# A change to a kernel

A Trainium2 kernel in raw Bass. Each change is traced through the code before it is run; then its result is given, and at the end why.

## The inputs

The reference program's inputs, by name, type and shape:

~~~text
L0_attn_x: float32 [8, 256, 128]
L0_attn_W_in: float32 [256, 128]
L0_attn_W_conv: float32 [128, 1, 4]
L0_attn_b_conv: float32 [128]
L0_attn_W_xproj: float32 [32, 128]
L0_attn_W_dt: float32 [128, 128]
L0_attn_b_dt: float32 [128]
L0_attn_A_log: float32 [128, 16]
L0_attn_ln_gamma: float32 [128]
L0_attn_ln_beta: float32 [128]
L0_attn_W_out: float32 [128, 128]
L0_attn_b_out: float32 [128]
L0_ffn_gate_w: float32 [8, 128]
L0_ffn_gate_up_w: float32 [8, 1024, 128]
L0_ffn_down_w: float32 [8, 128, 512]
~~~

## The kernel

This version passes the check below. Parts that the changes do not touch are left out, as marked.

~~~python
from contextlib import ExitStack
import concourse.bass as bass
from concourse import mybir
ALU = mybir.AluOpType
ACT = mybir.ActivationFunctionType
AX = mybir.AxisListType
F32 = mybir.dt.float32
F32R = mybir.dt.float32r
BF16 = mybir.dt.bfloat16
I32 = mybir.dt.int32
I16 = mybir.dt.int16
U32 = mybir.dt.uint32
P = 128
B, L, D = 8, 256, 128
T = B * L
C = T // P
GROUPS, GC = 4, C // 4
GT = GC * P
E, F, TOPK = 8, 512, 2
FC = F // P
J = TOPK * C
NT = (T * TOPK - E) // P + E
RING = 6
UNROLL = 6
HEAD, TAIL = 6, 3
LOOPS = (NT - TAIL - HEAD) // UNROLL
TURN_AHEAD, DOWN_AFTER = 2, 2
# ... lines 28 to 33 stand in the diff
WCOLS = GU + FC * D
N = 16
TAPS = 4
PAD = TAPS
BLEN = L + PAD
EPS = 1e-5
BC_PARTS = 3
BCR = BC_PARTS * 2 * N
IN_BANK, DECAY_BANK = 2, 4
Z_BANK = 4, 5, 6, 7
DT_BANK, BC_BANK = 6, 7
Y_AFTER = 2
PE_BC_AT, ACT_HI_AT, DVE_LO_AT, PE_DT_AT = 2, 5, 7, 5
ACT_ABS_AT, ACT_RELU_AT, ACT_EXP_AT, ACT_LN_AT = 8, 9, 9, 11
POOL_DELTA_AT, POOL_GATE_AT = 11, 12
ACT_BT_AT, PE_U_AT, ACT_U_AT = 10, 12, 15
Y_BANK = (0, 1, 0, 6)
ROUTER_BANK = 7
ROWS_FROM, ROWS_STEPS = 4, 8
TURN_BANK = 0
LOGITS_BANK = 2
CENTRED_BANK = 6
RAW_AT, HIT_AT, RANK_AT, OTHERS_AT = (7, 2 * C * E), (7, 3 * C * E), (6, 0), (6, C * E)
FAR = -3e38
START_BANK = 7
PIECES = (((0, 0, 2), (0, 2, 4), (1, 0, 4), (2, 0, 4), (3, 0, 4)),
# ... lines 60 to 63 left out
PREFIX_BANK = 1
# ... lines 65 to 76 left out
K_BLOCK = K_TILES + NT * JQ // 2
K_TILE = K_BLOCK + J // 2
K_P = K_TILE + NT
K_SEL = K_P + 1
K_ORDER = K_SEL + 2 * N
K_COLS = K_ORDER + E
# ... lines 83 to 88 left out
assert HEAD + LOOPS * UNROLL == NT - TAIL and UNROLL % RING == 0 and UNROLL % 6 == 0
# ... lines 90 to 99 left out
def tile_steps(engine, step):
    for i in range(HEAD):
        step(i, i % UNROLL, lambda k: (i + k) // RING)
    with engine.Fori(0, LOOPS) as m:
        for u in range(UNROLL):
            step(m * UNROLL + (HEAD + u), (HEAD + u) % UNROLL,
                 lambda k: m * (UNROLL // RING) + (HEAD + u + k) // RING)
    for i in range(NT - TAIL, NT):
        step(i, i % UNROLL, lambda k: (i + k) // RING)
# ... lines 109 to 118 left out
def macaron_block(nc, x_in, experts_in, consts_in, vectors_in, mats_in, out):
    with ExitStack() as ctx:
        def sb(name, shape, dt=F32):
            return ctx.enter_context(nc.sbuf_tensor(name, shape, dt))
        def sem(name):
            return ctx.enter_context(nc.semaphore(name))
        xn_dram = [nc.dram_tensor(f"xn_rows_{l}", (T, D), F32).ap() for l in range(2)]
        c_dram = nc.dram_tensor("c_rows", (GROUPS * N, GT), F32).ap()
        y_dram = [nc.dram_tensor(f"expert_rows_{l}", (TOPK * T, D), F32).ap() for l in range(2)]
        ps = ctx.enter_context(nc.psum_tensor("ps", [P, 8, 512], F32))
        consts = sb("consts", [P, K_COLS])
        vectors = sb("vectors", [P, V_COLS])
        mats = sb("mats", [P, M_COLS])
        ident = consts[:, K_IDENT:K_IDENT + P]
        tri_b = consts[:, K_TRI:K_IOTA].bitcast(BF16)
# ... lines 134 to 159 left out
        xn = sb("xn", [P, C, D])
        xnT = sb("xnT", [P, B, BLEN])
        stats = sb("stats", [P, C, 6])
        mv = sb("mv", [P, C, 2])
        var_e = sb("var_e", [P, C])
        rstd = sb("rstd", [P, C])
        yrstd = sb("yrstd", [P, C])
        var_y = sb("var_y", [P, C])
        shift = sb("shift", [P, C])
        neg_mean = sb("neg_mean", [P, C])
        shared = sb("shared", [P, 8 * GT])
        at_best = sb("at_best", [P, C, E])
        place = sb("place", [P, C, E])
        first = sb("first", [P, C])
        second_lg = sb("second_lg", [P, C, E])
        top = sb("top", [P, TOPK, C, E])
        picked = sb("picked", [P, C + 1, E], BF16)
        prod = sb("prod", [P, TOPK, C, E])
        best = sb("best", [P, TOPK, C])
        ldiff_raw = sb("ldiff_raw", [P, C])
        ldiff = sb("ldiff", [P, C])
        e2 = sb("e2", [P, C])
        den = sb("den", [P, C])
        half_w = sb("half_w", [P, TOPK, C])
        in_order = sb("in_order", [P, 3, C])
# ... lines 185 to 193 stand in the diff
        tile_end = sb("tile_end", [P, E])
        base = sb("base", [P, E])
        slot = sb("slot", [P, C, E])
        slot_of = sb("slot_of", [P, TOPK, C], I16)
        slot_i = sb("slot_i", [P, J], I16)
        slot_row = sb("slot_row", [P, J], I16)
        slot_tile = sb("slot_tile", [P, J], I16)
        JP = J // GROUPS
        PAIRS, PAIRS_G = J // JQ, JP // JQ
        iota_x = consts[:, K_IOTA:K_TILES].bitcast(BF16).rearrange("p (r j) -> p r j", j=JQ)
        tile_x = consts[:, K_TILES:K_BLOCK].bitcast(BF16).rearrange("p (t j) -> p t j", j=JQ)
        block_b = consts[:, K_BLOCK:K_TILE].bitcast(BF16)
        at_row, at_tile = 0, GROUPS * JP * P // 2
        at_ids = at_tile + J * NT // 2
        in_row = shared[:, at_row:at_tile].bitcast(BF16).rearrange("p (a r j) -> p a r j", a=PAIRS, j=JQ)
        in_tile = shared[:, at_tile:at_ids].bitcast(BF16).rearrange("p (a t j) -> p a t j", a=PAIRS, t=NT)
        ids_rhs = shared[:, at_ids:at_ids + J * NT].bitcast(BF16).rearrange(
            "p (v a t j) -> p v a t j", v=2, a=PAIRS, t=NT)
        put_f = sb("put_f", [P, NT])
        put_i = sb("put_i", [P, NT], I32)
        get_i = sb("get_i", [P, NT], I32)
        le_end = sb("le_end", [P, NT, E])
        exp_f = sb("exp_f", [P, NT])
        weights_i = sb("weights_i", [P, NT], I32)
        xg = sb("xg", [P, RING, D])
# ... lines 219 to 221 left out
        ysb = sb("ysb", [P, RING, D])
        ids = sb("ids", [P, NT])
        gate = sb("gate", [P, T])
# ... lines 225 to 234 left out
        bc = sb("bc", [BC_ROWS, T], F32R)
        c_sb = sb("c_sb", [BCR, T])
        bt = sb("bt", [P, 2, GC, N])
        ut = sb("ut", [P, 2, GC, D])
        scaled = sb("scaled", [P, 2, GC, D])
# ... lines 240 to 242 left out
        out_scaled = shared[:, 0:4 * GT].rearrange("p (q t) -> p q t", q=GROUPS)
        bx, hs = [rings[:, 0], rings[:, 1], gelu[:, 0], gelu[:, 1]], rings[:, 2:6]
        consts_in_s, vectors_in_s, mats_in_s = sem("consts_loaded"), sem("vectors_loaded"), sem("mats_loaded")
        consts_rest_s = sem("consts_rest_loaded")
        x_loaded = [sem(f"x_loaded_{g}") for g in range(GROUPS)]
        w_loaded, down_loaded = sem("w_loaded"), sem("down_loaded")
        dve_order, act_order, pool_order = sem("dve_order"), sem("act_order"), sem("pool_order")
        consts_ready = sem("consts_ready")
        setup_mm, setup_copied = sem("setup_mm"), sem("setup_copied")
        xnT_padded = sem("xnT_padded")
        var_ready, rstd_ready, shift_ready = sem("var_ready"), sem("rstd_ready"), sem("shift_ready")
        xn_ready = sem("xn_ready")
        xn_turned, xnT_ready = sem("xn_turned"), sem("xnT_ready")
        xn_stored = [sem(f"xn_stored_{g}") for g in range(GROUPS)]
        gate_centred, centred_copied = sem("gate_centred"), sem("centred_copied")
        logits_ready, ldiff_ready, e2_ready = sem("logits_ready"), sem("ldiff_ready"), sem("e2_ready")
        half_w_ready = sem("half_w_ready")
        picked_ready, prefix_ready = sem("picked_ready"), sem("prefix_ready")
        onehot_ready, onehot_used = sem("onehot_ready"), sem("onehot_used")
        in_tile_ready, rows_ready = sem("in_tile_ready"), sem("rows_ready")
        index_ready, experts_ready = sem("index_ready"), sem("experts_ready")
        gathered = [sem(f"gathered_{r}") for r in range(RING)]
        scattered = [sem(f"scattered_{r}") for r in range(RING)]
        x_turned, xT_ready = sem("x_turned"), sem("xT_ready")
        w_gate_ready, w_up_ready = sem("w_gate_ready"), sem("w_up_ready")
        gate_done, gelu_done = sem("gate_done"), sem("gelu_done")
# ... lines 269 to 275 stand in the diff
            sem("bc_made"), sem("dt_made"), sem("dt_read"), sem("exp_done"), sem("log_done"))
        bc_hi_done, bc_ready = sem("bc_hi_done"), sem("bc_ready")
        cb_added, decay_padded = sem("cb_added"), sem("decay_padded")
        delta_ready, dg_ready = sem("delta_ready"), sem("dg_ready")
        b_spread, decay_ready, sb_decay_ready = sem("b_spread"), sem("decay_ready"), sem("sb_decay_ready")
        sb_decay_padded = sem("sb_decay_padded")
        c_copied, c_stored, c_loaded = sem("c_copied"), sem("c_stored"), [sem(f"c_loaded_{r}") for r in range(C_RING)]
        bt_made, bt_copied, u_turned, u_copied = sem("bt_made"), sem("bt_copied"), sem("u_turned"), sem("u_copied")
        scaled_ready, scaled_turned = sem("scaled_ready"), sem("scaled_turned")
        bx_ready, h_ready, hc_ready, hc_summed = sem("bx_ready"), sem("h_ready"), sem("hc_ready"), sem("hc_summed")
        yT_ready, y_turned, out_done, out_added = sem("yT_ready"), sem("y_turned"), sem("out_done"), sem("out_added")
        router_mm, router_copied = sem("router_mm"), sem("router_copied")
        rows_made, out_rows_made = sem("rows_made"), sem("out_rows_made")
        out_scaled_s = sem("out_scaled")
        yvar_ready, yrstd_ready = sem("yvar_ready"), sem("yrstd_ready")
        stored = sem("stored")
        def spread(ap, axis, shape):
            return ap.unsqueeze(axis).to_broadcast(shape)
        def batch_pair(q):
            return xnT[:, 2 * q:2 * q + 2, PAD:BLEN]
        def y_bank(q):
            if isinstance(q, int):
                return ps[:, 7 - q % 2, :]
            return ps[:, bass.ds(q + 5, 1), :].rearrange("p o t -> p (o t)")
        def next_bank(q):
            if isinstance(q, int):
# ... lines 302 to 307 left out
        def grp(g):
            return slice(g * GC, (g + 1) * GC)
# ... lines 310 to 315 left out
        def _(sp):
            def store_c(q):
                sp.wait_ge(c_copied, q + 1)
                sp.dma_start(c_dram[q * N:(q + 1) * N], c_sb[BCR - N:BCR, group_cols(q)]).then_inc(c_stored, 16)
            def c_rows():
                store_c(0)
                for q in range(GROUPS):
                    sp.wait_ge(c_stored, 16 * (q + 1))
                    for n in range(N):
                        k = q * N + n
                        if n == C_STORE_AT and q + 1 < GROUPS:
                            store_c(q + 1)
                        if k == C_RING - 2:
                            sp.wait_ge(gate_ready, GROUPS)
                        if k >= C_RING:
                            sp.wait_ge(hc_ready, k - C_RING + 1)
                        sp.dma_start(c_row[k % C_RING], c_dram[k:k + 1].to_broadcast([P, GT])
                                     ).then_inc(c_loaded[k % C_RING], 16)
            sp.dma_start(consts[:, 0:K_FIRST], consts_in[:, 0:K_FIRST]).then_inc(consts_in_s, 16)
            for g in range(GROUPS):
                sp.dma_start(x[:, grp(g), :], x_in[:, grp(g), :]).then_inc(x_loaded[g], 16)
            sp.dma_start(consts[:, K_FIRST:K_COLS], consts_in[:, K_FIRST:K_COLS]).then_inc(consts_rest_s, 16)
            for e in range(E):
                sp.dma_start(w_gate_up[:, e, :], experts_in[:, e, 0:GU]).then_inc(w_loaded, 16)
            for l in range(2):
                rows = xn_dram[l].rearrange("(p c) d -> p c d", p=P)
                y_rows = y_dram[l].rearrange("(p k c) d -> p k c d", k=TOPK, p=P)
                for g in range(GROUPS):
                    wait_normalised(sp, 2 * l, g)
                    sp.dma_start(rows[:, grp(g), :], xn[:, grp(g), :]).then_inc(xn_stored[g], 16)
                if l == 0:
                    sp.dma_start(w_down[:], experts_in[:, :, GU:WCOLS]).then_inc(down_loaded, 16)
# ... lines 348 to 363 stand in the diff
                    c_rows()
# ... lines 365 to 370 stand in the diff
            order = [0]
            def chain(ins):
                order[0] += 1
                ins.then_inc(pool_order, 1)
                pool.wait_ge(pool_order, order[0])
            pool.memset(ones_b[:], 1.0)
            pool.memset(ones_f[:], 1.0)
            pool.memset(picked[:, C, :], 0.0)
            pool.memset(neg_one[:], -1.0)
            pool.memset(below[:], 0.0)
            pool.memset(eps[:], EPS)
            pool.memset(xnT[:, :, 0:PAD], 0.0).then_inc(xnT_padded, 1)
            pool.memset(sb_decay[:, :, 0:GT:L], 0.0).then_inc(sb_decay_padded, 1)
            chain(pool.memset(neg_half[:], -0.5))
            def rsqrt(s, g, groups=1):
                v = slice(g * GC, (g + groups) * GC)
                pool.wait_ge(var_ready, s * GROUPS + g + groups)
                pool.tensor_tensor(rstd[:, v], var_e[:, v], neg_half[:, v], ALU.pow).then_inc(rstd_ready, groups)
            def mean_shift(s, g, groups=1):
                v = slice(g * GC, (g + groups) * GC)
                pool.wait_ge(rstd_ready, s * GROUPS + g + groups)
                pool.tensor_tensor(shift[:, v], neg_mean[:, v], rstd[:, v], ALU.mult).then_inc(shift_ready, groups)
            def rsqrt_y(g):
                v = grp(g)
                pool.wait_ge(yvar_ready, g + 1)
                pool.tensor_tensor(yrstd[:, v], var_y[:, v], neg_half[:, v], ALU.pow).then_inc(yrstd_ready, 1)
            def add_output(q):
                pool.wait_ge(out_scaled_s, q + 1)
                pool.tensor_tensor(x[:, grp(q), :].rearrange("p c d -> p (c d)"),
                                   x[:, grp(q), :].rearrange("p c d -> p (c d)"), out_scaled[:, q],
                                   ALU.add).then_inc(out_added, 1)
            def ffn(l):
                t0 = l * NT
                def get(t):
                    r = t % RING
                    if t >= RING:
                        pool.wait_ge(x_turned, t0 + t - RING + 1)
                    pool.indirect_dma_start(
                        out=xg[:, r, :], out_offset=None, in_=xn_dram[l],
                        in_offset=bass.IndirectOffsetOnAxis(ap=get_i[:, t:t + 1].bitcast(U32), axis=0),
                        bounds_check=T - 1, oob_is_err=False).then_inc(gathered[r], 16)
                def put(t):
                    pool.wait_ge(y_ready, t0 + t + 1)
                    pool.indirect_dma_start(
                        out=y_dram[l], in_=ysb[:, t % RING, :], in_offset=None,
                        out_offset=bass.IndirectOffsetOnAxis(ap=put_i[:, t:t + 1].bitcast(U32), axis=0),
                        bounds_check=TOPK * T - 1, oob_is_err=False).then_inc(scattered[t % RING], 16)
# ... lines 418 to 420 left out
                for t in range(RING):
                    get(t)
                for t in range(RING, NT + PUT_AFTER):
# ... lines 424 to 427 left out
            def mamba():
# ... lines 429 to 434 left out
                pool.tensor_tensor(x[:], x[:], spread(out_c[:], 1, [P, C, D]), ALU.add).then_inc(cb_added, 1)
                pool.wait_ge(cb_added, 1)
                def add_delta(q):
                    pool.tensor_tensor(delta[:, group_cols(q)], delta[:, group_cols(q)], soft, ALU.add
# ... lines 439 to 480 left out
        def _(act):
# ... lines 482 to 486 left out
            def normalise(s, g):
                act.wait_ge(shift_ready, (GROUPS if s else 0) + g + 1)
                if s:
                    act.wait_ge(xn_stored[g], 16)
                for c in range(g * GC, (g + 1) * GC):
                    i = nc.scalar.activation(xn[:, c, :], x[:, c, :], ACT.Identity, bias=shift[:, c:c + 1],
                                             scale=rstd[:, c:c + 1])
                i.then_inc(xn_ready, 1)
            def scale_output(q):
                act.wait_ge(yrstd_ready, q + 1)
                act.wait_ge(out_done, q + 1)
                for c in range(GC):
                    i = nc.scalar.activation(out_scaled[:, q, c * P:(c + 1) * P], ps[:, 2 + q, c * P:(c + 1) * P],
                                             ACT.Copy, scale=yrstd[:, q * GC + c:q * GC + c + 1])
                i.then_inc(out_scaled_s, 1)
            def load_table(function, i):
                nc.scalar.activation(table_use[:, i:i + 1], consts[:, 0:1], function)
            def row_ids(l):
                act.wait_ge(in_tile_ready, l + 1)
                nc.scalar.activation(ids_rhs[:, 1], in_tile[:], ACT.Copy, scale=consts[:, K_P:K_P + 1]).then_inc(rows_ready, 1)
# ... lines 507 to 509 left out
            def ffn(l):
# ... lines 511 to 518 left out
                def gate_weights(t, slot):
                    at = act.snap(act_expert[slot % UNROLL], min_val=0, max_val=E - 1) * GU
# ... lines 521 to 547 left out
            def mamba():
# ... lines 549 to 558 left out
                def copy_bt(q, bank):
# ... lines 560 to 562 left out
                    nc.scalar.copy(bt[:, q % 2].rearrange("p c n -> p (c n)"), bank[:, 0:GC * N]).then_inc(bt_copied, 1)
# ... lines 564 to 607 left out
                def scale_u(q, n):
# ... lines 609 to 612 left out
                    for c in range(GC):
# ... lines 614 to 671 left out
            for g in range(GROUPS):
                normalise(0, g)
# ... lines 674 to 686 left out
            for g in range(GROUPS - 1):
                normalise(2, g)
            row_ids(1)
            normalise(2, GROUPS - 1)
# ... lines 691 to 693 left out
        def _(pe):
# ... lines 695 to 697 left out
            def turn_group(s, g):
# ... lines 699 to 705 left out
                for c in range(GC):
                    t = pe.transpose(ps[:, TURN_BANK + g % 2, c * P:(c + 1) * P], rows[:, g * GC + c, :], ident)
                t.then_inc(xn_turned, 1)
            flat_down = w_down[:].rearrange("p e w -> p (e w)")
            def centre_gate():
                pe.matmul(ps[:, CENTRED_BANK, 0:E], consts[:, K_CENTRE:K_CENTRE + P], consts[:, K_GATE:K_GATE + E],
                          start=True, stop=True).then_inc(gate_centred, 1)
            def logits(l, g):
                pe.wait_ge(xnT_ready, 2 * l * GROUPS + g + 1)
                for c in range(GC):
                    at = 2 * g + c // 2, PAD + (c % 2) * P
                    m = pe.matmul(ps[:, LOGITS_BANK, (g * GC + c) * E:(g * GC + c + 1) * E],
# ... lines 718 to 737 left out
            def setup():
# ... lines 739 to 742 left out
                pe.matmul(ps[:, SETUP_BANK[1], 0:P], consts[:, K_CENTRE:K_CENTRE + P], out_g[:],
# ... lines 744 to 746 left out
            def ffn(l):
                t0 = l * NT
                def turn_x(t, slot, n):
                    r = slot % RING
                    pe.wait_ge(gathered[r], (l * PER_SLOT[r] + n + 1) * 16)
# ... lines 752 to 783 left out
                def weights_at(slot, width):
                    return pe.snap(weights_reg[slot % UNROLL], min_val=0, max_val=E - 1) * width
# ... lines 786 to 807 left out
            def mamba():
# ... lines 809 to 847 left out
                def turned_b(q, bank):
                    for c in range(GC):
# ... lines 850 to 852 left out
                def turn_u(q):
                    pe.wait_ge(dg_ready, q + 1)
                    for c in range(GC):
# ... lines 856 to 874 left out
                def turn_scaled(q, n):
                    pe.wait_ge(scaled_ready, turned_before(q, n) + 1)
                    pe.wait_ge(h_ready, q * N + n - 3)
                    for c in range(GC):
# ... lines 879 to 939 left out
                def y_rows(q):
                    pe.wait_ge(yT_ready, q + 1)
                    for c in range(GC):
                        m = pe.transpose(ps[:, Y_BANK[q], c * P:(c + 1) * P], y_chunk(q, c), ident)
                    m.then_inc(y_turned, 1)
                def through_w_out(q):
                    for c in range(GC):
# ... lines 947 to 954 left out
                def through_out_gate(q):
                    for c in range(q * GC, (q + 1) * GC):
                        m = pe.matmul(ps[:, ROUTER_BANK, (C + c) * E:(C + c + 1) * E], y_chunk(q, c % GC), out_gate[:, 0:E],
# ... lines 958 to 1014 left out
        def _(dve):
            order = [0]
            def chain(ins):
                order[0] += 1
                ins.then_inc(dve_order, 1)
                dve.wait_ge(dve_order, order[0])
            def statistics(rows, g, ready_sem, var=var_e, negate=False):
                for c in range(GC):
                    i = dve.bn_stats(stats[:, g * GC + c, :], rows(c))
                chain(i)
                for c in range(GC):
                    i = dve.bn_aggr(mv[:, g * GC + c, :], stats[:, g * GC + c, :])
                chain(i)
                if negate:
                    dve.tensor_tensor(neg_mean[:, grp(g)], mv[:, grp(g), 0], neg_one[:, grp(g)], ALU.mult)
                dve.tensor_tensor(var[:, grp(g)], mv[:, grp(g), 1], eps[:, grp(g)], ALU.add).then_inc(ready_sem, 1)
            def input_statistics(g, negate=False):
                statistics(lambda c: x[:, g * GC + c, :], g, var_ready, negate=negate)
            def normalise(s, g):
                dve.wait_ge(rstd_ready, s * GROUPS + g + 1)
                if s:
                    dve.wait_ge(xn_stored[g], 16)
                for c in range(g * GC, (g + 1) * GC):
                    i = dve.tensor_scalar(xn[:, c, :], x[:, c, :], mv[:, c, 0:1], rstd[:, c:c + 1],
                                          ALU.subtract, ALU.mult)
                i.then_inc(xn_ready, 1)
            def route(l):
# ... lines 1042 to 1045 left out
                def take(rows, k):
                    chain(dve.tensor_reduce(best[:, k], rows, AX.X, ALU.max))
                    chain(dve.tensor_tensor(hit, rows, spread(best[:, k], 2, shape), ALU.is_equal))
                    chain(dve.tensor_tensor(rank, hit, spread(consts[:, K_ORDER:K_ORDER + E], 1, shape), ALU.mult))
                    chain(dve.tensor_reduce(first[:], rank, AX.X, ALU.min))
                    chain(dve.tensor_tensor(top[:, k], rank, spread(first[:], 2, shape), ALU.is_equal))
                dve.wait_ge(logits_ready, GROUPS)
                take(rows, 0)
                chain(dve.scalar_tensor_tensor(out=others, in0=top[:, 0], scalar=FAR, in1=rows,
                                               op0=ALU.mult, op1=ALU.add))
                take(others, 1)
                dve.tensor_tensor(picked[:, 0:C, :], top[:, 0], top[:, 1], ALU.add).then_inc(picked_ready, 1)
# ... lines 1058 to 1062 left out
                counts = ps[:, PREFIX_BANK, C * E:(C + 1) * E]
                with nc.allow_low_precision(reason="whole numbers up to 5000"):
                    chain(dve.tensor_scalar(ntile[:], counts, float(P - 1), None, ALU.add))
                chain(dve.tensor_scalar(ntile[:], ntile[:], -P, None, ALU.bitwise_and))
                chain(dve.tensor_tensor_scan(tile_end[:], ones_f[:], ntile[:], 0.0, ALU.mult, ALU.add))
                chain(dve.tensor_tensor(base[:], tile_end[:], ntile[:], ALU.subtract))
                chain(dve.tensor_tensor(slot[:], spread(base[:], 1, [P, C, E]),
                                        ps[:, PREFIX_BANK, 0:C * E].rearrange("p (c e) -> p c e", e=E), ALU.add))
                chain(dve.tensor_tensor(prod[:], top[:], spread(slot[:], 1, [P, TOPK, C, E]), ALU.mult))
                with nc.allow_low_precision(reason="one term of the sum is not 0, and it is a whole number"):
                    chain(dve.tensor_reduce(slot_of[:], prod[:], AX.X, ALU.add))
                dve.tensor_tensor(slot_i[:, 0:C], slot_of[:, 0], slot_of[:, 1], ALU.min)
                chain(dve.tensor_tensor(slot_i[:, C:J], slot_of[:, 0], slot_of[:, 1], ALU.max))
                dve.tensor_scalar(slot_row[:], slot_i[:], P - 1, None, ALU.bitwise_and)
                chain(dve.tensor_scalar(slot_tile[:], slot_i[:], -P, None, ALU.bitwise_and))
# ... lines 1078 to 1085 left out
                dve.tensor_tensor(ids_rhs[:, 0], in_tile[:], blocks(block_b, NT), ALU.mult)
                for g in range(GROUPS):
                    dve.tensor_tensor(in_row[:, g * PAIRS_G:(g + 1) * PAIRS_G], spread(iota_x, 1, [P, PAIRS_G, P, JQ]),
                                      blocks(slot_row[:, g * JP:(g + 1) * JP], P), ALU.is_equal).then_inc(onehot_ready, 1)
                dve.wait_ge(rstd_ready, (2 * l + 1) * GROUPS)
                dve.tensor_tensor(ldiff[:], ldiff_raw[:], rstd[:], ALU.mult).then_inc(ldiff_ready, 1)
                chain(dve.tensor_tensor(le_end[:], spread(consts[:, K_TILE:K_TILE + NT], 2, [P, NT, E]),
                                        spread(tile_end[:], 1, [P, NT, E]), ALU.is_ge))
                dve.wait_ge(onehot_used, (l + 1) * GROUPS)
                chain(dve.tensor_scalar(put_f[:], ps[:, 4, NT:2 * NT], float(J), float(J * P), ALU.mult, ALU.add))
                chain(dve.tensor_tensor(put_i[:], put_f[:], ps[:, 4, 0:NT], ALU.add))
                dve.tensor_scalar(get_p[:], put_i[:], 1, T - C, ALU.logical_shift_right, ALU.bitwise_and)
                chain(dve.tensor_scalar(get_c[:], put_i[:], C - 1, None, ALU.bitwise_and))
                dve.tensor_tensor(get_i[:], get_p[:], get_c[:], ALU.add).then_inc(index_ready, 1)
                chain(dve.tensor_reduce(exp_f[:], le_end[:], AX.X, ALU.add))
                dve.tensor_scalar(weights_i[:], exp_f[:], float(E - 1), None, ALU.min).then_inc(experts_ready, 1)
            def second_weights(l):
                dve.wait_ge(e2_ready, l + 1)
                for i, relation in enumerate((ALU.is_lt, ALU.is_gt, ALU.is_lt)):
                    dve.tensor_tensor(in_order[:, i], slot_of[:, 0], slot_of[:, 1], relation)
                chain(dve.tensor_scalar(den[:], e2[:], 1.0, None, ALU.add))
                chain(dve.reciprocal(den[:], den[:]))
                dve.tensor_scalar(half_w[:, 0], den[:], 0.5, None, ALU.mult)
                chain(dve.tensor_tensor(half_w[:, 1], den[:], e2[:], ALU.mult))
                chain(dve.tensor_scalar(half_w[:, 1], half_w[:, 1], 0.5, None, ALU.mult))
                dve.tensor_tensor(straight[:], in_order[:, 0:TOPK], half_w[:], ALU.mult)
# ... lines 1112 to 1124 stand in the diff
                dve.wait_ge(vectors_in_s, 16)
                for k in range(TAPS):
                    dve.tensor_scalar(conv_rows[:, k, :], mats[:, M_INX:M_INX + D], vectors[:, V_CONV + k:V_CONV + k + 1],
                                      None, ALU.mult)
                dve.tensor_scalar(out_g[:], mats[:, M_OUT:M_OUT + D], vectors[:, V_GAMMA:V_GAMMA + 1], None, ALU.mult)
                dve.tensor_copy(beta_b[:], vectors[:, V_BETA:V_BETA + 1].to_broadcast([P, P])).then_inc(consts_ready, 1)
            def output_constant():
                dve.wait_ge(setup_mm, 3)
                dve.tensor_tensor(out_c[:], ps[:, SETUP_BANK[2], 0:P], mats[:, M_BOUT:M_BOUT + D], ALU.add
                                  ).then_inc(setup_copied, 1)
            def ffn(l):
                t0 = l * NT
                def read_expert(t, slot):
                    dve.reg_load(dve_expert[slot % UNROLL], weights_i[0:1, bass.ds(t, 1)])
                def up_weights(t, slot):
                    at = dve.snap(dve_expert[slot % UNROLL], min_val=0, max_val=E - 1) * GU
                    if past(t0 + t - W_SLOTS + 1):
                        dve.wait_ge(up_done, t0 + t - W_SLOTS + 1)
                    dve.wait_ge(w_loaded, 16 * E)
                    dve.tensor_copy(w_now[:, slot % W_SLOTS, F:GU], flat_gate_up[:, bass.ds(at + F, F)]).then_inc(w_up_ready, 1)
                def h_act(t, slot):
                    dve.wait_ge(up_done, t0 + t + 1)
                    if past(t0 + t - H_SLOTS + 1):
                        dve.wait_ge(down_done, t0 + t - H_SLOTS + 1)
                    for i, half in enumerate(HALVES):
                        dve.wait_ge(gelu_done, 2 * (t0 + t) + i + 1)
                        dve.tensor_tensor(hact[:, slot % H_SLOTS, half], ps[:, UP_BANK[slot % 2], half],
                                          gelu[:, slot % 2, half], ALU.mult).then_inc(hact_done, 1)
                def y_copy(t, slot, n):
                    r = slot % RING
                    dve.wait_ge(down_done, t0 + t + 1)
                    if past(l * PER_SLOT[r] + n):
                        dve.wait_ge(scattered[r], (l * PER_SLOT[r] + n) * 16)
                    dve.tensor_copy(ysb[:, r, :], ps[:, RESULT_BANK[slot % 2], 0:D]).then_inc(y_ready, 1)
                def step(i, slot, rounds):
                    if within(i + TURN_AHEAD + 1):
                        read_expert(i + TURN_AHEAD + 1, slot + TURN_AHEAD + 1)
                    h_act(i, slot)
                    for lag in lags_of_step(i):
                        y_copy(i - lag, slot - lag, rounds(-lag))
                    if within(i + TURN_AHEAD):
                        up_weights(i + TURN_AHEAD, slot + TURN_AHEAD)
                    if l == 0 and isinstance(i, int) and i == NT - TAIL:
                        setup()
                dve.wait_ge(experts_ready, l + 1)
                for t in range(TURN_AHEAD + 1):
# ... lines 1171 to 1190 stand in the diff
                    m = dve.scalar_tensor_tensor(out=x[:, at, :], in0=hi_rows[g][:, c, :], scalar=row_w[:, 1, at:at + 1],
                                                 in1=x[:, at, :], op0=ALU.mult, op1=ALU.add)
                m.then_inc(x_moved, 1)
            def moved_statistics(i):
                dve.wait_ge(x_moved, i + 1)
                input_statistics(PIECES[0][i][0])
            def mamba():
                def gate_product(q):
                    dve.wait_ge(silu_done, q + 1)
                    dve.wait_ge(z_done, q + 1)
                    dve.tensor_tensor(gate[:, q * GT:(q + 1) * GT], ps[:, Z_BANK[q], :], silu[:, q % 2, :],
                                      ALU.mult).then_inc(gate_ready, 1)
                def bc_lo(q, bank):
# ... lines 1204 to 1219 stand in the diff
                dve.wait_ge(x_moved, len(PIECES[0]))
                gate_product(0)
                input_statistics(PIECES[0][4][0])
                normalise(1, 3)
                gate_product(1)
                bc_lo(0, ps[:, BC_BANK, :])
                dve.wait_ge(gate_ready, 2)
                for bank in range(2):
                    dve.memset(ps[:, DECAY_BANK + bank, 0:GT:L], 0.0).then_inc(decay_padded, 1)
                dve.wait_ge(log_done, 1)
                dve.tensor_tensor(delta[:, 0:GT], delta[:, 0:GT], soft, ALU.add).then_inc(delta_ready, 1)
                dve.wait_ge(delta_ready, 1)
                dve.tensor_tensor(gate[:, 0:GT], gate[:, 0:GT], delta[:, 0:GT], ALU.mult).then_inc(dg_ready, 1)
                def y_add(q, bank=None):
                    dve.wait_ge(hc_summed, (q + 1) * N)
                    at = xnT[:, bass.ds(q * 2, 2), PAD:BLEN]
                    dve.tensor_tensor(y_cols(q), (y_bank(q) if bank is None else bank).rearrange("p (b t) -> p b t", b=2), at,
                                      ALU.add).then_inc(yT_ready, 1)
                def b_times_input(q, n, bank=B_BANK):
                    if n not in PLAIN:
                        return
                    dve.wait_ge(b_spread, plain_before(q, n) + 1)
                    if n % 2 and bank == B_BANK:
                        to = row = ps[:, S_BANK + side(n), :]
                    else:
                        if bank == B_BANK and past(q * N + n - 3):
                            dve.wait_ge(h_ready, q * N + n - 3)
                        to, row = bx[1 if n == 1 else side(n)], ps[:, bank, :]
                    dve.tensor_tensor(to, row, gate[:, bass.ds(q * GT, GT)],
                                      ALU.mult).then_inc(bx_ready, 1)
                def scan(q, n, first):
                    k = q * N + n
                    if n in TURNED:
                        dve.wait_ge(scaled_turned, turned_before(q, n) + 1)
                    else:
                        dve.wait_ge(bx_ready, plain_before(q, n) + 1)
                    dve.wait_ge(sb_decay_ready if n % 2 else decay_ready, halves_before(q, n) + 1)
                    kept = sb_decay[:, side(n), :] if n % 2 else ps[:, DECAY_BANK + side(n), :]
                    added = ps[:, S_BANK + side(n), :] if n % 2 else bx[side(n)]
                    if first and n == 1:
                        added = bx[1]
                    if not first:
                        dve.wait_ge(hc_ready, k - 3)
                    dve.tensor_tensor_scan(hs[:, n % 4, :], kept, added, 0.0, ALU.mult, ALU.add).then_inc(h_ready, 1)
                def prepare(q, n):
                    if n == DVE_LO_AT:
                        bc_lo(q + 1, next_bank(q))
                dve.wait_ge(dg_ready, 1)
                b_times_input(0, 0)
                b_times_input(0, 1, PREP_BANK)
                scan(0, 0, True)
                scan(0, 1, True)
                gate_product(2)
                gate_product(3)
                dve.wait_ge(h_ready, 2)
                b_times_input(0, 2)
                for n in range(2, N):
                    if n == N - 1:
                        scan(0, n, False)
                        dve.wait_ge(dg_ready, 2)
                    b_times_input((n + 1) // N, (n + 1) % N)
                    prepare(0, n)
                    if n < N - 1:
                        scan(0, n, n < 4)
                with dve.Fori(1, GROUPS - 1) as q:
                    for n in range(N):
                        if n == N - 1:
                            scan(q, n, False)
                            dve.wait_ge(dg_ready, q + 2)
                        b_times_input(q + (n + 1) // N, (n + 1) % N)
                        prepare(q, n)
                        if n < N - 1:
                            scan(q, n, False)
                        if n == Y_AFTER:
                            y_add(q - 1, next_bank(q))
# ... lines 1295 to 1306 left out
                y_statistics(2)
                y_statistics(3)
                dve.wait_ge(out_rows_made, GROUPS)
                dve.wait_ge(rows_made, ROWS_STEPS)
                dve.wait_ge(router_copied, 2)
                shape = [P, C, E]
                chain(dve.tensor_tensor(deviation[:], var_e[:], rstd[:], ALU.mult))
                chain(dve.tensor_tensor(row_part[:], ps[:, ROUTER_BANK, 0:C * E].rearrange("p (c e) -> p c e", e=E),
                                        spread(deviation[:], 2, shape), ALU.mult))
                chain(dve.tensor_tensor(row_part[:], row_part[:], spread(out_gate[:, E:2 * E], 1, shape), ALU.add))
                dve.wait_ge(yrstd_ready, GROUPS)
                chain(dve.tensor_tensor(out_part[:], ps[:, ROUTER_BANK, C * E:2 * C * E].rearrange("p (c e) -> p c e", e=E),
                                        spread(yrstd[:], 2, shape), ALU.mult))
                chain(dve.tensor_tensor(in_psum(*RAW_AT), row_part[:], out_part[:], ALU.add))
            def output_statistics(g):
                dve.wait_ge(out_added, g + 1)
                input_statistics(g, True)
            dve_expert = [dve.alloc_register(f"dve_expert_{r}") for r in range(UNROLL)]
            dve.wait_ge(xnT_padded, 1)
            for g in range(GROUPS):
                dve.wait_ge(x_loaded[g], 16)
                input_statistics(g, True)
            dve.wait_ge(consts_rest_s, 16)
            dve.wait_ge(xnT_padded, 1)
            route(0)
            ffn(0)
# ... lines 1333 to 1340 stand in the diff
    import numpy as np
    k = np.zeros((P, K_COLS), np.float32)
    i = np.arange(P)
    def halved(rows):
        bits = np.ascontiguousarray(np.broadcast_to(rows, (P, rows.shape[-1])), np.float32).view(np.uint32) >> 16
        return bits.astype(np.uint16).view(np.float32)
    k[:, K_TRI:K_IOTA] = halved((i[:, None] < i[None, :]).astype(np.float32))
    k[:, K_IOTA:K_TILES] = halved(np.repeat(np.arange(P), JQ))
    k[:, K_TILES:K_BLOCK] = halved(np.repeat(P * np.arange(NT), JQ))
    k[:, K_BLOCK:K_TILE] = halved(np.arange(J))
    k[:, K_CENTRE:K_CENTRE + P] = np.eye(P) - 1.0 / P
    k[:, K_IDENT:K_IDENT + P] = np.eye(P)
    k[:, K_TILE:K_TILE + NT] = P * np.arange(NT)
    k[:, K_P] = i - P
    k[:, K_ORDER:K_ORDER + E] = np.arange(E) - E
    k[:, K_GATE:K_GATE + E] = gate_w.T
    k[0:2 * 2 * N, K_SEL:K_SEL + 2 * N] = (i[0:2 * 2 * N, None] % (2 * N)) == np.arange(2 * N)
    return k
def kernel(**inputs):
    import numpy as np
    import concourse.bacc as bacc
    from concourse.bass_utils import run_bass_kernel_spmd
    a = {k.split("_", 2)[2]: np.asarray(v) for k, v in inputs.items()}
    col = lambda v: v.reshape(P, -1)
    gu = a["gate_up_w"].transpose(2, 0, 1)
    dn = a["down_w"].reshape(E, D, FC, P).transpose(3, 0, 2, 1).reshape(P, E, FC * D)
    arrays = {
        "x_rows": a["x"].reshape(C, P, D).transpose(1, 0, 2),
        "experts": np.concatenate([gu, dn], axis=2),
        "consts": _constants(a["gate_w"]),
        "vectors": np.concatenate([col(a["b_conv"]), col(a["b_dt"]), col(a["ln_gamma"]), col(a["ln_beta"]),
                                   a["W_conv"].reshape(D, TAPS), a["A_log"]], axis=1),
        "mats": np.concatenate([a["W_in"][:D], a["W_in"][D:].T, a["W_dt"].T, a["W_out"].T,
                                np.broadcast_to(a["b_out"], (P, D))] + [a["W_xproj"].T] * BC_PARTS, axis=1),
# ... lines 1375 to 1383 left out
~~~

## The check

Each version is built for the chip and then run in the instruction-level simulator with its race detector on. The run must end, and the outputs must be finite and agree with the reference within bounds. A version can fail by a data race, a semaphore race, a deadlock, NaN or inf, wrong values, a read of memory that it has not written, or a refusal by the build. The simulator fills memory that was never written with NaN and refuses most reads of bytes that still belong to an earlier tile.

## Change 1, to the kernel above

~~~diff
--- before.py
+++ after.py
@@ -28,6 +28,7 @@
 X_SLOTS, W_SLOTS, H_SLOTS = 3, 3, 3
 assert TURN_AHEAD == 2 and DOWN_AFTER == 2 and TURN_AHEAD < TAIL and DOWN_AFTER <= HEAD
 PUT_AFTER = RING + TURN_AHEAD + DOWN_AFTER
+LEAST_TILES = T * TOPK // P
 PER_SLOT = tuple(len(range(r, NT, RING)) for r in range(RING))
 HALVES = slice(0, F // 2), slice(F // 2, F)
 GU = 2 * F
@@ -185,9 +186,9 @@
         straight = sb("straight", [P, TOPK, C])
         crossed = sb("crossed", [P, TOPK, C])
         row_w = sb("row_w", [P, TOPK, C])
-        below = sb("below", [P, RING * max(PER_SLOT)])
-        lo_tiles = sb("lo_tiles", [P, RING])
-        lo_count = sb("lo_count", [P, RING], I32)
+        below = sb("below", [P, TOPK, RING * max(PER_SLOT)])
+        tiles_in = sb("tiles_in", [P, TOPK, RING])
+        row_count = sb("row_count", [P, TOPK, RING], I32)
         get_p = sb("get_p", [P, NT], I32)
         get_c = sb("get_c", [P, NT], I32)
         ntile = sb("ntile", [P, E], I16)
@@ -269,7 +270,8 @@
         up_done, hact_done = sem("up_done"), sem("hact_done")
         down_done, y_ready = sem("down_done"), sem("y_ready")
         y_loaded = [[sem(f"y_loaded_{l}_{i}") for i in range(len(PIECES[l]))] for l in range(2)]
-        lo_known, lo_landed, lo_loaded, lo_added = sem("lo_known"), sem("lo_landed"), sem("lo_loaded"), sem("lo_added")
+        rows_known, lo_loaded, lo_added = sem("rows_known"), sem("lo_loaded"), sem("lo_added")
+        rows_landed = sem("rows_landed")
         x_moved = sem("x_moved")
         conv_done, z_done, silu_done, gate_ready = sem("conv_done"), sem("z_done"), sem("silu_done"), sem("gate_ready")
         bc_made, dt_made, dt_read, exp_done, log_done = (
@@ -348,16 +350,19 @@
                     sp.wait_ge(gathered[RING - 1], 16)
                     sp.dma_start(mats[:], mats_in).then_inc(mats_in_s, 16)
                     sp.dma_start(vectors[:], vectors_in).then_inc(vectors_in_s, 16)
-                sp.wait_ge(lo_known, l + 1)
-                counts = [sp.value_load(lo_count[0:1, r:r + 1], min_val=16 * (l * PER_SLOT[r] + 1),
-                                        max_val=16 * (l + 1) * PER_SLOT[r]) for r in range(RING)]
-                for r in range(RING):
-                    sp.wait_ge(scattered[r], counts[r])
-                sp.sem_inc(lo_landed, 1)
-                sp.wait_ge(lo_landed, l + 1)
+                sp.wait_ge(rows_known, l + 1)
+                def rows_of(k):
+                    least = 1 if k == 0 else LEAST_TILES
+                    counts = [sp.value_load(row_count[0:1, k, r:r + 1],
+                                            min_val=16 * (l * PER_SLOT[r] + len(range(r, least * RING if k == 0 else least, RING))),
+                                            max_val=16 * (l + 1) * PER_SLOT[r]) for r in range(RING)]
+                    for r in range(RING):
+                        sp.wait_ge(scattered[r], counts[r])
+                    sp.sem_inc(rows_landed, 1)
+                    sp.wait_ge(rows_landed, TOPK * l + k + 1)
+                rows_of(0)
                 sp.dma_start(lo_rows, y_rows[:, 0]).then_inc(lo_loaded, 16)
-                for r in range(RING):
-                    sp.wait_ge(scattered[r], 16 * (l + 1) * PER_SLOT[r])
+                rows_of(1)
                 for i, (g, a, b) in enumerate(PIECES[l]):
                     sp.dma_start(hi_rows[g][:, a:b], y_rows[:, 1, g * GC + a:g * GC + b]).then_inc(y_loaded[l][i], 16)
                 if l == 0:
@@ -365,6 +370,8 @@
             for i, (g, a, b) in enumerate(PIECES[1]):
                 sp.wait_ge(x_moved, len(PIECES[0]) + i + 1)
                 sp.dma_start(out[:, g * GC + a:g * GC + b, :], x[:, g * GC + a:g * GC + b, :]).then_inc(stored, 16)
+            for r in range(RING):
+                sp.wait_ge(scattered[r], 16 * 2 * PER_SLOT[r])
             sp.wait_ge(stored, 16 * len(PIECES[1]))
         @block.gpsimd
         def _(pool):
@@ -1112,13 +1119,15 @@
                 chain(dve.tensor_tensor(crossed[:], in_order[:, 1:1 + TOPK], half_w[:], ALU.mult))
                 dve.tensor_tensor(row_w[:, 0], straight[:, 0], straight[:, 1], ALU.add)
                 dve.tensor_tensor(row_w[:, 1], crossed[:, 0], crossed[:, 1], ALU.add).then_inc(half_w_ready, 1)
-            def count_lo_tiles(l):
-                chain(dve.tensor_scalar(below[:, 0:NT], consts[:, K_TILE:K_TILE + NT], base[:, E - 1:E], None, ALU.is_lt))
-                chain(dve.tensor_reduce(lo_tiles[:], below[:].rearrange("p (m r) -> p r m", r=RING), AX.X, ALU.add))
+            def count_tiles(l):
+                for k, end in enumerate((base, tile_end)):
+                    i = dve.tensor_scalar(below[:, k, 0:NT], consts[:, K_TILE:K_TILE + NT], end[:, E - 1:E], None, ALU.is_lt)
+                chain(i)
+                chain(dve.tensor_reduce(tiles_in[:], below[:].rearrange("p k (m r) -> p k r m", r=RING), AX.X, ALU.add))
                 for r in range(RING):
-                    i = dve.tensor_scalar(lo_count[:, r:r + 1], lo_tiles[:, r:r + 1], 16.0, 16.0 * l * PER_SLOT[r],
+                    i = dve.tensor_scalar(row_count[:, :, r], tiles_in[:, :, r], 16.0, 16.0 * l * PER_SLOT[r],
                                           ALU.mult, ALU.add)
-                i.then_inc(lo_known, 1)
+                i.then_inc(rows_known, 1)
             def setup():
                 dve.tensor_copy(sel_r[:], consts[:, K_SEL:K_SEL + 2 * N])
                 dve.wait_ge(mats_in_s, 16)
@@ -1171,20 +1180,21 @@
                     read_expert(t, t)
                 for t in range(TURN_AHEAD):
                     up_weights(t, t)
-                count_lo_tiles(l)
+                count_tiles(l)
                 second_weights(l)
                 tile_steps(dve, step)
                 y_copy(NT - 1, (NT - 1) % UNROLL, (NT - 1) // RING)
-            def add_lo(l):
+            def add_lo(l, i):
+                g, a, b = PIECES[l][i]
                 dve.wait_ge(half_w_ready, l + 1)
                 dve.wait_ge(lo_loaded, 16 * (l + 1))
-                for c in range(C):
+                for c in range(g * GC + a, g * GC + b):
                     m = dve.scalar_tensor_tensor(out=x[:, c, :], in0=lo_rows[:, c, :], scalar=row_w[:, 0, c:c + 1],
                                                  in1=x[:, c, :], op0=ALU.mult, op1=ALU.add)
                 m.then_inc(lo_added, 1)
             def add_hi(l, i):
                 g, a, b = PIECES[l][i]
-                dve.wait_ge(lo_added, l + 1)
+                dve.wait_ge(lo_added, l * len(PIECES[0]) + i + 1)
                 dve.wait_ge(y_loaded[l][i], 16)
                 for c in range(a, b):
                     at = g * GC + c
@@ -1204,16 +1214,20 @@
                     dve.wait_ge(bc_hi_done, q + 1)
                     part = bc[0:2 * N, group_cols(q)]
                     dve.tensor_tensor(part, bank[0:2 * N], part.bitcast(F32), ALU.subtract).then_inc(bc_ready, 1)
-                add_lo(0)
-                output_constant()
+                add_lo(0, 0)
+                add_lo(0, 1)
                 add_hi(0, 0)
                 add_hi(0, 1)
+                output_constant()
                 moved_statistics(1)
+                add_lo(0, 2)
+                normalise(1, 0)
                 add_hi(0, 2)
-                normalise(1, 0)
+                add_lo(0, 3)
                 moved_statistics(2)
                 add_hi(0, 3)
                 normalise(1, 1)
+                add_lo(0, 4)
                 moved_statistics(3)
                 add_hi(0, 4)
                 normalise(1, 2)
@@ -1333,8 +1347,10 @@
             mamba()
             route(1)
             ffn(1)
-            add_lo(1)
+            add_lo(1, 0)
             for i in range(len(PIECES[1])):
+                if i + 1 < len(PIECES[1]):
+                    add_lo(1, i + 1)
                 add_hi(1, i)
 _INS = ["x_rows", "experts", "consts", "vectors", "mats"]
 def _constants(gate_w):
~~~

### Trace

1. The hunks in order.
 - Constant `LEAST_TILES = T * TOPK // P`.
 - `below` becomes [P, 2, 42], `tiles_in` [P, 2, 6] and `row_count` [P, 2, 6] I32.
 - `rows_known` and `rows_landed` replace `lo_known` and `lo_landed`.
 - SP: `rows_of(0)` guards the `lo_rows` load. `rows_of(1)` replaces the wait for every scatter before the `hi_rows` loads.
 - SP tail: a wait for all scatters.
 - DVE: `count_tiles` counts against both `base` and `tile_end`.
 - DVE: `add_lo(l, i)` works by piece, with one `lo_added` per piece.
 - DVE in `mamba`: `add_lo` is interleaved, `output_constant` moves after `add_hi(0, 1)`, and `normalise(1, 0)` moves before `add_hi(0, 2)`.
 - DVE tail: `add_lo(1, i + 1)` runs one ahead of `add_hi(1, i)`.

2. Constants. T = 2048, C = 16, NT = 4088 // 128 + 8 = 39, and `PER_SLOT` = (7, 7, 7, 6, 6, 6). LEAST_TILES = 4096 / 128 = 32. The sum of the rounded-up expert counts is at least 32 tiles and at most 39. For k = 1 the minimum is `len(range(r, 32, 6))` = 6, 6, 5, 5, 5, 5. For k = 0, `least * RING` = 6 gives 1 per slot, as before. At l = 1, r = 2, the bounds for k = 1 are 16*(7+5) = 192 and 16*14 = 224. A total of 32 tiles gives 5*16 + 112 = 192, and 39 gives 224. The bounds hold.

3. Count buffers. `below[:, k, 0:NT]` writes columns 0..38. Columns 39..41 of both k come from `pool.memset(below[:], 0.0)`, issued before the memset that increments `xnT_padded`, on which DVE waits. The view `p k (m r) -> p k r m` is [P, 2, 6, 7] and reduces to [P, 2, 6], which is `tiles_in`'s shape. `chain(i)` waits on the second `tensor_scalar`. The Trainium skill's PSUM page calls the VectorE queue strict FIFO, so the first compare is behind it too. The reduce output is fp32. The six `row_count[:, :, r]` writes cover all 12 columns, and the last carries `rows_known`. The operands are ordinary SBUF tensors, fp32 but for the I32 `row_count`, and the compares take a [P, 1] scalar, which is legal for this engine. Growth is under 300 bytes per partition.

4. Could DVE overwrite `row_count` in layer 1 while SP still reads k = 1 of layer 0? SP loads those values before issuing the hi DMAs. `add_hi` waits on `y_loaded[0][i]`, and layer 1's count comes after that on DVE. The reads are ordered before the rewrite.

5. Does k = 1 cover every hi row? A hi slot lies below `tile_end[:, E-1]`. With 34 tiles, r = 0 counts tiles 0, 6, .., 30, which is 6, and waits for 96. r = 5 counts 5, .., 29, which is 5, and waits for 80. Tiles 34..38 hold no token: `put_f` is J*0 + J*P = 4096 and the ids add nothing, so `put_i` is 4096. `bounds_check=TOPK * T - 1` is 4095, so these puts write no DRAM row. Reading `y_rows[:, 1]` while they are pending touches nothing they write. For k = 0 the lower of two distinct experts is at most 6, so all its slots lie under `base[:, E-1]`.

6. Can a wait of 80 be met by a mix of two scatters? The Trainium skill's DMA page warns that two DMAs in flight on one semaphore can fill each other's counts. Here `y_copy` waits `scattered[r] >= (l*PER_SLOT[r] + n)*16` before refilling the slot, and `put` waits `y_ready`. Tile t+6 is therefore never scattered before tile t has fully landed. In layer 1, n = 0 waits for 16*PER_SLOT[r], which absorbs layer 0's last puts. Each threshold has one meaning.

7. `rows_landed`: SP increments it to 1, 2 in layer 0 and 3, 4 in layer 1. The waits are `TOPK * l + k + 1` = 1, 2, 3, 4. It is one sequencer in order, so there is no cycle and no ambiguity.

8. What else did the removed full wait order? It also implied that all 39 tiles had been computed before `hi_rows` was written. Now, with 34 tiles in use, the load may start while PE, ACT and DVE still work on tiles 34..38. If `hi_rows[g]` shares bytes with `ysb`, `hact`, `gelu` or the weight slots, that is a race. The definitions of `hi_rows`, `lo_rows`, `rings` and `c_row` are left out. `lo_rows` was already loaded early in the passing version; for `hi_rows` the printed lines give no overlap. Similarly `ysb` has its own allocation, and its rewrite in layer 1 waits on `scattered`. This remains the open exposure.

9. `lo_added`. `PIECES[0]` has 5 entries. Layer 0 yields 1..5, and `add_hi(0, i)` waits i+1. In layer 1, `add_lo(1, i)` yields 6+i and `add_hi(1, i)` waits 5+i+1. Order in layer 0: lo0, lo1, hi0, hi1, lo2, hi2, lo3, hi3, lo4, hi4. Every lo precedes its hi, so there is no hang. In layer 1, lo0, lo1, hi0, lo2, hi1 and on to the last also satisfy it. Pieces (0,0,2) and (0,2,4) map to chunks 0..1 and 2..3, while (3,0,4) maps to 12..15, so all 16 chunks are added once.

10. Statistics on moved x. `moved_statistics(1)` waits `x_moved >= 2`, which means hi0 and hi1 of group 0. `moved_statistics(2)` waits 3 for group 1, after hi2. All printed waits on `x_moved` imply the matching lo. `normalise(1, 0)` needs `rstd_ready >= 5`; Pool raises it after `var_ready >= 5`, which `moved_statistics(1)` produced earlier. Nothing it needs is now behind it.

11. `normalise(1, 0)` writes `xn` chunks 0..3 with lo groups 2 and 3 unread. If `lo_rows` shared `xn` in chunk order, only the consumed group 0 would be overwritten. Likewise `normalise(1, 1)` follows lo3 and `normalise(1, 2)` follows lo4. The order is consistent even then.

12. `output_constant` reads `SETUP_BANK[2]` after `setup_mm >= 3`. It now follows two `add_hi` calls but still precedes `moved_statistics(1)`, so no `xn_ready` of stage 1, and hence no PE transpose of that stage, comes before it. `setup_copied` is still incremented once.

13. Layer 1 output. SP stores piece i after `x_moved >= 5+i+1`, while DVE adds lo to another piece, so the chunks are disjoint. The final loop waits for 16*2*PER_SLOT[r], so no scatter outlives the kernel.

14. Weighing. Counts, bounds, semaphores and the DRAM coverage all close. The riskiest new access is the `hi_rows` load before the empty tiles finish: its DRAM side closes with `bounds_check=TOPK * T - 1` and `rows_of(1)`, while its SBUF side rests on unprinted placements, where a data race would be the failure if any. The forecast is that the version passes.

Verdict before the run: it passes the check (chance of passing: 69 in 100).

### Result

The version failed with a data race.

~~~text
RaceCondition: Single-core race (core 0)
WRITE(put_i) without proper synchronization with prior op READ(put_i) that updates scattered_5 to 96, but this WRITE only waited on scattered_5 >= 80.
Prior Instruction I-819 :  PL DMACopy out=[dt.float32@expert_rows_0_set:[[128, 4096], [1, 128]]] in=[dt.float32@ysb_set+640:[[768, 128], [1, 128]], dt.uint32@put_i_set+35:[[39, 128], [1, 1]], R[Pool_val_4095_817]] queue=qPoolDynamic mode=Copy oob_is_err=False cce_op=AluOpType.bypass single_packet=False ant_dge_precooked=False  update:S[scattered_5]+=16
Current Instruction I-6512 : DVE TensorTensor wait:S[dve_order]>=91 out=[dt.int32@put_i_set:[[39, 128], [1, 39]]] in=[dt.float32@put_f_set:[[39, 128], [1, 39]], dt.float32@ps_set+2048:[[4096, 128], [1, 39]]] op=AluOpType.add  update:S[dve_order]++1
~~~

## Why change 1 failed

Another version passed the same check. Against the failing version:

~~~diff
--- before.py
+++ after.py
@@ -352,9 +352,8 @@
                     sp.dma_start(vectors[:], vectors_in).then_inc(vectors_in_s, 16)
                 sp.wait_ge(rows_known, l + 1)
                 def rows_of(k):
-                    least = 1 if k == 0 else LEAST_TILES
-                    counts = [sp.value_load(row_count[0:1, k, r:r + 1],
-                                            min_val=16 * (l * PER_SLOT[r] + len(range(r, least * RING if k == 0 else least, RING))),
+                    least = [len(range(r, LEAST_TILES, RING)) if k else 1 for r in range(RING)]
+                    counts = [sp.value_load(row_count[0:1, k, r:r + 1], min_val=16 * (l * PER_SLOT[r] + least[r]),
                                             max_val=16 * (l + 1) * PER_SLOT[r]) for r in range(RING)]
                     for r in range(RING):
                         sp.wait_ge(scattered[r], counts[r])
@@ -1278,6 +1277,8 @@
                 def prepare(q, n):
                     if n == DVE_LO_AT:
                         bc_lo(q + 1, next_bank(q))
+                for r in range(RING):
+                    dve.wait_ge(scattered[r], 16 * PER_SLOT[r])
                 dve.wait_ge(dg_ready, 1)
                 b_times_input(0, 0)
                 b_times_input(0, 1, PREP_BANK)
~~~

The unordered pair is the scatter of tile 35 in layer 0, which reads its offsets from `put_i[:, t:t + 1]` (`put_i_set+35`, source `ysb_set+640`, slot 5), and layer 1's rewrite `chain(dve.tensor_tensor(put_i[:], put_f[:], ps[:, 4, 0:NT], ALU.add))`, I-6512.

Slot 5 has six tiles: 5, 11, 17, 23, 29, 35. Tile 35's scatter brings `scattered_5` to 96. DVE's own wait in `y_copy` for tile 35 reaches only 5 * 16 = 80. The removed `sp.wait_ge(scattered[r], 16 * (l + 1) * PER_SLOT[r])` required 96 before the hi loads, and `add_hi` waits on `y_loaded`, so DVE inherited it. `rows_of(1)` waits only for tiles in use; with at most 35 in use, slot 5's count is 80.

The rule comes from the message and the Trainium skill's DMA page: the full completion semaphore orders a DMA's accesses.

The second hunk restores that order by adding `dve.wait_ge(scattered[r], 16 * PER_SLOT[r])` on DVE inside `mamba`, before `route(1)`. It is a real cure. The first hunk keeps the same minima: 1 for k = 0, and 6, 6, 5, 5, 5, 5 for k = 1.

On a chip the whole mixer lies between the pair, and the code does not say when the offsets are read. Harm is unclear, not run.

The trace in hindsight. Step 8 asked the right question, "What else did the removed full wait order?", but answered it only with buffers that `hi_rows` might share and with `ysb`. The scatter's other SBUF operand, `ap=put_i[:, t:t + 1].bitcast(U32)`, was never listed. Step 5 treated an empty tile's pending put as harmless because bounds checking drops its DRAM rows; its reads of `put_i` and `ysb` remain. Step 4 checked the layer 1 rewrite of `row_count` and stopped there.

Step 6 is right that layer 1's n = 0 wait absorbs the last puts for `ysb`, but that wait stands in `ffn(1)`, after `route(1)` has rewritten `put_i`. Step 13 relies on the final SP loop, which is later still. Step 14 therefore wrongly placed the remaining risk in unprinted placements. The printed `put`, `route`, `y_copy` and call order gave 80 against 96 before any run.

To carry over. When a full wait on an indirect DMA's semaphore is narrowed to the transfers that carry useful rows, list every operand of the skipped transfers, the offset column included, and find what orders each one's next rewrite.
